# A change to a kernel

A Trainium2 kernel in raw Bass. Each change is traced through the code before it is run; then its result is given, and at the end why.

## The inputs

From the reference program:

~~~python
kernel_name = 'mk_seq_postln_d2_jaxref_r8_95e276'
~~~

The reference program's inputs, by name, type and shape:

~~~text
L0_attn_x: float32 [4, 512, 128]
L0_attn_ln_g: float32 [128]
L0_attn_ln_b: float32 [128]
L0_attn_W_h: float32 [128, 512]
L0_attn_b_h: float32 [512]
L0_attn_W_qk: float32 [128, 128]
L0_attn_b_qk: float32 [128]
L0_attn_os_gamma: float32 [4, 128]
L0_attn_os_beta: float32 [4, 128]
L0_attn_rel_emb: float32 [32, 1]
L0_attn_W_out: float32 [256, 128]
L0_attn_b_out: float32 [128]
L0_ffn_Wg: float32 [128, 8]
L0_ffn_We: float32 [8, 128, 128]
L1_attn_w_qkv: float32 [384, 128]
L1_attn_wq_map: float32 [8, 8]
L1_attn_bq_map: float32 [8]
L1_attn_wk_map: float32 [8, 8]
L1_attn_bk_map: float32 [8]
L1_attn_w_out: float32 [128, 128]
L1_ffn_bn_gamma: float32 [128]
L1_ffn_bn_beta: float32 [128]
L1_ffn_w_q: float32 [2048, 128]
L1_ffn_keys_p: float32 [8, 32, 2, 128]
L1_ffn_down: float32 [8192, 128]
L1_ffn_up: float32 [8192, 128]
~~~

## The kernel

This version passes the check below. Parts that the changes do not touch are left out, as marked.

~~~python
import itertools
from contextlib import ExitStack
import numpy as np
import concourse.bass as bass
from concourse import mybir
ALU = mybir.AluOpType
ACT = mybir.ActivationFunctionType
X = mybir.AxisListType.X
F32 = mybir.dt.float32
BF16 = mybir.dt.bfloat16
F16 = mybir.dt.float16
U32 = mybir.dt.uint32
P = 128
EPS = 1e-5
# ... lines 15 to 22 left out
def wait(eng, s, b, k=None):
    eng.wait_ge(s.h, s.at(b, s.per if k is None else k))
# ... lines 25 to 44 left out
def build(nc, x, ln_g, ln_b, W_h, b_h, W_qk, b_qk, os_gamma, os_beta, rel_emb, W_out, b_out, Wg, We,
          w_qkv, wq_map, bq_map, wk_map, bk_map, w_out, bn_gamma, bn_beta, w_q, keys_p, down, up, out):
    B, N, D = x.shape
    HID = W_h.shape[1] // 2
    EC = HID // P
    GROUP = 32
    T = N // P
    E = Wg.shape[1]
    HEADS, HD = D // wq_map.shape[0], wq_map.shape[0]
    QUADS = HEADS // 4
    NH, NK, _, KD = keys_p.shape
    K = 8
    SETS = 2 * NH
    EH = NK * NK // P
    PAIRS = T // 2
    ctx = ExitStack()
    with ctx:
        def sb(name, shape, dt=F32):
            return ctx.enter_context(nc.sbuf_tensor(name, shape, dt))
        def sem(name, per=1):
            s = Sem(ctx.enter_context(nc.semaphore(name)), per)
            return s
        psum = ctx.enter_context(nc.psum_tensor("psum", [P, 8, 512], F32))
        bank = [psum[:, i, :] for i in range(8)]
        ident = sb("ident", [P, P])
# ... lines 70 to 73 left out
        minus_half = sb("minus_half", [P, 1])
# ... lines 75 to 90 left out
        wout1, wout1_t = sb("wout1", [P, P]), sb("wout1_t", [P, P])
# ... lines 92 to 94 left out
        x3t = sb("x3t", [P, B * N])
        x3 = sb("x3", [P, B * T, P])
        bn_raw = sb("bn_raw", [P, B, 6])
# ... lines 98 to 113 left out
        def bc(ap, shape):
            return ap.broadcast_to(shape)
        shared = Shared()
        shared.B, shared.D, shared.E, shared.EC, shared.EH, shared.GROUP = B, D, E, EC, EH, GROUP
        shared.HD, shared.HEADS, shared.HID, shared.K, shared.N, shared.NH = HD, HEADS, HID, K, N, NH
        shared.NK, shared.PAIRS, shared.QUADS, shared.SETS, shared.T, shared.arrived = NK, PAIRS, QUADS, SETS, T, arrived
        shared.b_col, shared.bank, shared.bc, shared.bet, shared.bh_gate, shared.bh_v = b_col, bank, bc, bet, bh_gate, bh_v
        shared.bias_t, shared.bn_b, shared.bn_g, shared.bn_mv, shared.bn_raw, shared.bn_scale = bias_t, bn_b, bn_g, bn_mv, bn_raw, bn_scale
# ... lines 122 to 129 left out
        shared.gam, shared.ident, shared.iota_e, shared.iota_hi, shared.iota_k, shared.iota_lo = gam, ident, iota_e, iota_hi, iota_k, iota_lo
        shared.keysim, shared.map_bias, shared.minus_half, shared.out, shared.same_quad, shared.upw = keysim, map_bias, minus_half, out, same_quad, upw
        shared.wcomb, shared.we, shared.wg, shared.wh, shared.wout0, shared.wout1_t = wcomb, we, wg, wh, wout0, wout1_t
        shared.wqk, shared.x3, shared.x3t, shared.x_in, shared.xall = wqk, x3, x3t, x_in, xall
# ... lines 134 to 136 left out
def layers(nc, v):
    B, N, D, T, E, EC, HID = v.B, v.N, v.D, v.T, v.E, v.EC, v.HID
# ... lines 139 to 145 stand in the diff
    with ctx:
        def sb(name, shape, dt=F32):
            return ctx.enter_context(nc.sbuf_tensor(name, shape, dt))
        def sem(name, per=1):
            return Sem(ctx.enter_context(nc.semaphore(name)), per)
# ... lines 151 to 165 left out
        x1t = sb("x1t", [P, N])
        lsum = sb("lsum", [P, T])
        gate = sb("gate", [P, T, E])
        top, topi = sb("top", [P, T, 8]), sb("topi", [P, T, 8], U32)
        hits, chosen, kept = sb("hits", [P, 2, T, E]), sb("chosen", [P, T, E]), sb("kept", [P, T])
        wexp = sb("wexp", [P, T, E])
        z2 = sb("z2", [P, T, P])
        x2 = sb("x2", [P, T, P])
        x_stats, x_mv, x_rstd = sb("x_stats", [P, T, 6]), sb("x_mv", [P, T, 2]), sb("x_rstd", [P, T, 1])
        a_stats, a_mv, a_rstd = sb("a_stats", [P, T, 6]), sb("a_mv", [P, T, 2]), sb("a_rstd", [P, T, 1])
        x2t = sb("x2t", [P, N])
        pm = sb("pm", [P, T, 2 * HEADS, HD])
# ... lines 178 to 184 left out
        k_t = sb("k_t", [P, T, QUADS, P], F16)
        q_hi, q_lo = sb("q_hi", [P, T, QUADS, P], F16), sb("q_lo", [P, T, QUADS, P], F16)
        s_hi, s_lo = sb("s_hi", [P, 2, 4, N], F16), sb("s_lo", [P, 2, 4, N], F16)
        ident16 = sb("ident16", [P, P], F16)
        masked0 = sb("masked0", [P, 4, N])
        masked = (masked0, feat[:, 0:2].rearrange("p t i h f -> p (t i h f)").rearrange("p (g n) -> p g n", g=4))
# ... lines 191 to 197 left out
        y, yt, z3 = sb("y", [P, T, P]), sb("yt", [P, N]), sb("z3", [P, T, P])
        b_stats, b_mv, b_rstd = sb("b_stats", [P, T, 6]), sb("b_mv", [P, T, 2]), sb("b_rstd", [P, T, 1])
        ones16, bias_rows = sb("ones16", [P, P], BF16), sb("bias_rows", [P, 2, HID], BF16)
        KD, SETS, NH, NK, EH = v.KD, v.SETS, v.NH, v.NK, v.EH
# ... lines 202 to 206 left out
        keys_mm, keys_ok, down_mm, down_ok = sem("keys_mm"), sem("keys_ok"), sem("down_mm", 2), sem("down_ok", 2)
# ... lines 208 to 210 left out
        def load_run(eng, group, run):
            pos, n, first, step = run
            src = bass.AP(v.rel_emb.tensor, v.rel_emb.offset + first, [[step, n], [1, 1]])
# ... lines 214 to 217 left out
        qk_ok, gate_ok, val_ok = sem("qk_ok"), sem("gate_ok", EC), sem("val_ok", 2)
        rows_clear, rows_ok = sem("rows_clear"), sem("rows_ok")
# ... lines 220 to 223 left out
        xres_ok, x1_ok = sem("xres_ok", 2), sem("x1_ok", T)
# ... lines 225 to 231 stand in the diff
        v1_ok, vrest_ok, v2_ok, v3_ok = sem("v1_ok"), sem("vrest_ok"), sem("v2_ok"), sem("v3_ok")
# ... lines 233 to 244 stand in the diff
            @block.sync
# ... lines 246 to 277 left out
            def _(act):
# ... lines 279 to 282 left out
                def a_qk(b):
                    wait(act, qk_mm, b)
                    if b:
                        wait(act, lin_ok, b - 1)
                        wait(act, quad_ok, b - 1)
                    nc.scalar.activation(qk_t[:], bank[1][:], ACT.Silu, bias=v.bqk_col[:]).then_inc(qk_ok.h, 1)
                def a_heads(b):
                    if b:
                        wait(act, sim_mm, b - 1)
                    else:
                        arrived(act, "heads")
                    act.wait_ge(qk_ok.h, b + 1)
                    for h in (0, 2):
                        nc.scalar.activation(heads_t[:, h, :], qk_t[:], ACT.Identity, bias=v.bet[:, h:h + 1],
                                             scale=v.gam[:, h:h + 1]).then_inc(quad_ok.h, 1)
                def a_gate(b, c):
                    if b:
                        wait(act, gated_ok, b - 1)
                    wait(act, gate_mm, b, c + 1)
                    nc.scalar.activation(gate_t[:, c, :], bank[c][:], ACT.Silu, bias=v.bh_gate[:, c:c + 1])\
                        .then_inc(gate_ok.h, 1)
                def a_val(b, i):
                    act.wait_ge(val_mm.h, 2 * b + i + 1)
                    nc.scalar.activation(val[:, 2 * i:2 * i + 2, :], bank[2 + i][:].rearrange("p (t e) -> p t e", t=2),
                                         ACT.Silu).then_inc(val_ok.h, 1)
                def a_link(b):
                    wait(act, link_mm, b)
                    nc.scalar.copy(link[:].rearrange("p t d -> p (t d)"), bank[3][:]).then_inc(link_ok.h, 1)
                def a_kv(b):
                    wait(act, kv_mm, b)
                    nc.scalar.mul(kv[:], bank[0][:, 0:HID], 1.0 / N).then_inc(kv_ok.h, 1)
                def a_x1t(b):
                    wait(act, x1t_mm, b)
                    nc.scalar.copy(x1t[:], bank[0][:]).then_inc(x1t_ok.h, 1)
# ... lines 317 to 325 stand in the diff
                                   psum[:, 4 + 2 * i:6 + 2 * i, 0:2 * P]).then_inc(pm_ok.h, 1)
                def b_values(b, i):
                    wait(act, qkv_mm, b, 2 * i + 2)
                    nc.scalar.copy(values[:, 2 * i:2 * i + 2],
                                   psum[:, 4 + 2 * i:6 + 2 * i, 2 * P:3 * P].rearrange("p t (h d) -> p t h d", d=HD))\
                        .then_inc(v_ok.h, 1)
                def b_value_head(b):
                    wait(act, v_ok, b)
                    nc.scalar.copy(vparts[:, :, :, 0, 0:HD], values[:]).then_inc(v1_ok.h, 1)
# ... lines 335 to 339 left out
                def b_features(b, i):
                    tiles = slice(2 * i, 2 * i + 2)
# ... lines 342 to 346 left out
                def b_value_part(b):
                    wait(act, vrest_ok, b)
                    nc.scalar.copy(vparts[:, :, :, 1, 0:HD], vrest[:]).then_inc(v2_ok.h, 1)
                def b_transposed(b, u):
# ... lines 351 to 353 left out
                    nc.scalar.copy(k_t[:, u].rearrange("p c t -> p (c t)"), bank[q + 1]).then_inc(ft_ok.h, 1)
                def b_high_scores(b, u, groups=range(4)):
                    for g in groups:
                        wait(act, masked_ok, b, 4 * u + g + 1)
                        if u >= 2 and g == 0:
                            wait(act, num_mm, b, u - 1)
                        nc.scalar.copy(s_hi[:, u % 2, g, :], masked[u % 2][:, g, :]).then_inc(shi_ok.h, 1)
                def b_state_head(b):
                    wait(act, st_ok, b)
                    nc.scalar.copy(part[0], state_flat).then_inc(st1_ok.h, 1)
                def b_state_rest(b):
                    wait(act, st_rest, b)
                    nc.scalar.copy(part[1], state_flat).then_inc(st2_ok.h, 1)
                def b_yt(b):
                    wait(act, yt_mm, b)
# ... lines 369 to 375 stand in the diff
                load, rows = v.load, v.rows
# ... lines 377 to 400 left out
                nc.scalar.copy(ident16[:], ident[:]).then_inc(ident16_ok.h, 1)
                a_x1t(0)
# ... lines 403 to 423 stand in the diff
                        a_link(a)
# ... lines 425 to 443 left out
                        a_exp(a)
# ... lines 445 to 460 stand in the diff
                    xs = v.xall[:, T * b:T * b + T, :]
                    nc.gpsimd.tensor_tensor(xs, xs, xs, ALU.add).then_inc(xres_ok.h, 1)
# ... lines 463 to 467 left out
                def a_heads(b, h):
                    if b:
                        wait(pool, out_mm, b - 1)
                    wait(pool, qk_ok, b)
                    nc.gpsimd.tensor_scalar(heads_t[:, h, :], qk_t[:], v.gam[:, h:h + 1], v.bet[:, h:h + 1],
                                            ALU.mult, ALU.add).then_inc(lin_ok.h, 1)
                def b_negative(b, i):
                    rows = slice(4 * HEADS * i, 4 * HEADS * (i + 1))
                    wait(pool, min_ok, b, i + 1)
                    nc.gpsimd.tensor_tensor(pe_in[:, rows, 1, :], bc(pmin[:, rows].unsqueeze(2), [P, 4 * HEADS, HD]),
                                            pm[:, 2 * i:2 * i + 2].rearrange("p t h d -> p (t h) d"),
                                            ALU.subtract).then_inc(neg_ok.h, 1)
                def b_value_parts(b, i):
# ... lines 481 to 484 left out
                    else:
                        wait(pool, v2_ok, b)
                        nc.gpsimd.tensor_tensor(vparts[:, :, :, 2, 0:HD], vrest[:], vparts[:, :, :, 1, 0:HD],
                                                ALU.subtract).then_inc(v3_ok.h, 1)
                def b_low_scores(b, u, groups=range(4)):
# ... lines 490 to 495 stand in the diff
                def b_state_rest(b):
                    wait(pool, st1_ok, b)
                    nc.gpsimd.tensor_tensor(state_flat, state_flat, part[0], ALU.subtract).then_inc(st_rest.h, 1)
                def b_state_low(b):
                    wait(pool, st2_ok, b)
                    nc.gpsimd.tensor_tensor(part[2], state_flat, part[1], ALU.subtract).then_inc(st3_ok.h, 1)
# ... lines 502 to 547 left out
                a_heads(0, 3)
                a_heads(0, 1)
                a_residual(0)
                wait(pool, attn_ok, 0)
                a_residual(1)
# ... lines 553 to 567 stand in the diff
                        root(a_var, a_root, a_rstd, a, 1)
                    b_low_scores(b, 0)
                    b_low_scores(b, 1, (0, 1))
                    b_state_rest(b)
                    b_low_scores(b, 1, (2, 3))
                    b_state_low(b)
# ... lines 574 to 597 stand in the diff
                    dve.wait_ge(v.x_in[b].h, 16)
                    spread_of(lambda u: v.xall[:, T * b + u, :], x_stats, x_mv, x_rstd, x_var)
                def a_xh(b):
                    wait(dve, x_root, b)
                    normal(lambda u: v.xall[:, T * b + u, :], lambda u: xh(b, u), x_mv, x_rstd, xh_ok)
# ... lines 603 to 621 left out
                def a_x1(b):
                    wait(dve, a_root, b, 1)
# ... lines 624 to 650 left out
                def a_experts(b, p):
                    for e in range(E):
                        for t in range(2):
                            u = 2 * p + t
                            if e == 0:
# ... lines 656 to 662 stand in the diff
                                ins.then_inc(own.h, 1)
# ... lines 664 to 675 stand in the diff
                    wait(dve, pm_ok, b, i + 1)
                    nc.vector.tensor_reduce(pmin[:, rows], half, X, ALU.min).then_inc(min_ok.h, 1)
                    step(nc.vector.tensor_reduce(pmax[:, rows], half, X, ALU.max))
                    nc.vector.tensor_tensor(pe_in[:, rows, 0, :], half,
                                            bc(pmax[:, rows].unsqueeze(2), [P, 4 * HEADS, HD]),
                                            ALU.subtract).then_inc(pos_ok.h, 1)
# ... lines 682 to 690 left out
                def b_low_keys(b, i):
                    wait(dve, khi_ok, b, i + 1)
                    for u in (2 * i, 2 * i + 1):
                        nc.vector.scalar_tensor_tensor(
                            k16[:, u, :, 2 * HD:4 * HD], feat[:, u, 1, :, 0:2 * HD], FEAT_SCALE,
                            k16[:, u, :, 0:2 * HD], ALU.mult, ALU.subtract).then_inc(k16_ok.h, 1)
                def b_low_queries(b, u):
                    wait(dve, qhi_ok, b, u + 1)
                    nc.vector.scalar_tensor_tensor(
                        q_lo[:, u].rearrange("p c t -> p (c t)"), bank[4 + 2 * (u % 2)], FEAT_SCALE,
                        q_hi[:, u].rearrange("p c t -> p (c t)"), ALU.mult, ALU.subtract).then_inc(qlo_ok.h, 1)
# ... lines 702 to 713 stand in the diff
                        state[:].rearrange("p t c g f -> p (t c) g f"),
                        bank[6][:, 0:(T - 1) * HEADS * VW].rearrange("p (t g f) -> p t g f", g=4, f=VW),
                        bc(v.same_quad[:].unsqueeze(1).unsqueeze(3), [P, (T - 1) * QUADS, 4, VW]), ALU.mult))
                    for u in range(1, T - 1):
                        ins = nc.vector.tensor_tensor(state[:, u], state[:, u], state[:, u - 1], ALU.add)
                        if u < T - 2:
                            step(ins)
                    ins.then_inc(st_ok.h, 1)
                def b_summed(b, u):
                    wait(dve, num_mm, b, u + 1)
                    nc.vector.tensor_reduce(
                        sums[:, u], bank[7 - u % 2][:, 0:HEADS * 3 * VW].rearrange("p (h a f) -> p h f a", a=3, f=VW),
                        X, ALU.add).then_inc(sums_ok.h, 1)
                def b_y(b):
                    wait(dve, sums_ok, b)
                    step(nc.vector.tensor_scalar(den[:], sums[:, :, :, HD], 1e-6 * SCORE_SCALE, None, ALU.max))
                    step(nc.vector.reciprocal(den[:], den[:]))
                    nc.vector.tensor_tensor(y[:].rearrange("p t (h d) -> p t h d", d=HD), sums[:, :, :, 0:HD],
                                            bc(den[:].unsqueeze(3), [P, T, HEADS, HD]), ALU.mult)\
# ... lines 733 to 739 stand in the diff
                    spread_of(lambda u: z3[:, u, :], b_stats, b_mv, b_rstd, b_var)
                def b_x3(b):
                    wait(dve, b_root, b)
# ... lines 743 to 749 stand in the diff
                    nc.vector.tensor_copy(v.iota_k[:], iota_u[:, 0:v.K])
                    nc.vector.tensor_copy(v.iota_hi[:], bc(iota_u[:, 0:EH].unsqueeze(2), [P, EH, 2]))
                    step(nc.vector.tensor_copy(v.iota_lo[:], bc(iota_u[:].unsqueeze(2), [P, P, 2])))
# ... lines 753 to 761 left out
                def bias_parts(i, src):
# ... lines 763 to 773 left out
                    nc.vector.tensor_tensor(bias_rows[64:65, i], rest[64:65], middle[64:65], ALU.subtract)\
                        .then_inc(rows_ok.h, 1)
                    dve.wait_ge(rows_ok.h, i + 1)
# ... lines 777 to 788 left out
                def keys():
                    dve.wait_ge(keys_mm.h, 1)
                    nc.vector.tensor_copy(keys_t[:].rearrange("p a s k -> p (a s k)"), bank[6][:]).then_inc(keys_ok.h, 1)
# ... lines 792 to 815 left out
                a_shift(0)
# ... lines 817 to 836 stand in the diff
                    b_low_keys(b, 1)
# ... lines 838 to 844 left out
                    b_masked(b, 0, (0, 1))
                    if a < B:
                        a_z_spread(a)
# ... lines 848 to 879 stand in the diff
                def a_xht(b):
                    for u in range(T):
                        wait(pe, xh_ok, b, u + 1)
                        ins = nc.tensor.transpose(bank[XHT_BANK[b]][:, P * u:P * u + P], xh(b, u), ident[:])
                    ins.then_inc(xht_mm.h, 1)
# ... lines 885 to 891 stand in the diff
                        wait(pe, qk_ok, b)
                    nc.tensor.matmul(bank[c][:], v.wh[:, HID + P * c:HID + P * c + P], normed_t(b),
                                     start=True, stop=True).then_inc(gate_mm.h, 1)
                def a_val(b, i):
                    if b:
                        wait(pe, y_used, b - 1)
# ... lines 898 to 901 left out
                    if b == 0 and i == 0:
                        pe.wait_ge(rows_ok.h, 1)
# ... lines 904 to 906 left out
                def a_sim(b):
                    wait(pe, quad_ok, b)
                    wait(pe, val_ok, b)
                    for u in range(T):
                        q = slice(P * u, P * u + P)
                        ins = nc.tensor.matmul(bank[2][:, q], heads_t[:, 2, q], heads_t[:, 0, q], start=True, stop=True)
# ... lines 913 to 918 stand in the diff
                    ins.then_inc(link_mm.h, 1)
                def a_kv(b):
                    wait(pe, link_ok, b)
                    wait(pe, val_ok, b)
# ... lines 923 to 949 left out
                def a_logits(b):
                    wait(pe, x1t_ok, b)
                    for u in range(T):
                        ins = nc.tensor.matmul(bank[1][:, E * u:E * u + E], x1t[:, P * u:P * u + P], v.wg[:],
                                               start=True, stop=True)
                    ins.then_inc(logit_mm.h, 1)
                def a_experts(b, u):
# ... lines 957 to 983 stand in the diff
                                         skip_group_check=True).then_inc(qkv_mm.h, 1)
# ... lines 985 to 1014 left out
                def b_scores(b, u, halves=(0, 1)):
                    if u == 0:
# ... lines 1017 to 1028 stand in the diff
                    o, first = bank[7 - u % 2], True
                    if u == 1:
                        wait(pe, st3_ok, b)
                    elif u >= 2:
                        wait(pe, sums_ok, b, u - 1)
                    if u:
                        for c in range(QUADS):
                            at = 4 * 3 * VW * c
                            for q in (q_hi, q_lo):
                                nc.tensor.matmul(o[:, at:at + 4 * 3 * VW], q[:, u, c, :],
# ... lines 1039 to 1045 stand in the diff
                            at = 3 * VW * h
                            nc.tensor.matmul(o[:, at:at + 2 * VW], s_lo[:, u % 2, g, q],
# ... lines 1048 to 1054 left out
                def b_z3(b):
                    wait(pe, y_ok, b)
                    for u in range(T):
                        ins = nc.tensor.transpose(bank[6][:, P * u:P * u + P], y[:, u, :], ident[:])
# ... lines 1059 to 1071 stand in the diff
                    for i in range(2):
# ... lines 1073 to 1075 left out
                def combine():
# ... lines 1077 to 1081 left out
                    nc.tensor.transpose(bank[5][:, 3 * P:4 * P], v.wout1[:], ident[:]).then_inc(comb_mm.h, 1)
# ... lines 1083 to 1147 left out
                a_qk(1)
# ... lines 1149 to 1168 stand in the diff
                        a_outt(a, 0)
# ... lines 1170 to 1178 left out
                    if a < B:
# ... lines 1180 to 1208 stand in the diff
    B, N, T, NH, NK, K, SETS, EH = v.B, v.N, v.T, v.NH, v.NK, v.K, v.SETS, v.EH
    bank, ident, bc, arrived = v.bank, v.ident, v.bc, v.arrived
# ... lines 1211 to 1221 left out
    with ctx:
        def sb(name, shape, dt=F32):
            return ctx.enter_context(nc.sbuf_tensor(name, shape, dt))
        def sem(name, per=1):
            return Sem(ctx.enter_context(nc.semaphore(name)), per)
# ... lines 1227 to 1255 left out
        stats, mv, rstd = sb("stats4", [P, 2, 6]), sb("mv4", [P, 2, 2, 2]), sb("rstd4", [P, 2, 2, 1])
# ... lines 1257 to 1267 left out
        out_mm, var_ok, rstd_ok, shift_ok = sem("out4_mm"), sem("var4_ok"), sem("rstd4_ok"), sem("shift4_ok")
        o4_ok, stored = sem("o4_ok"), (sem("stored0", 16), sem("stored1", 16))
        own = sem("dve_own4", 0)
        with nc.Block() as block:
# ... lines 1272 to 1280 left out
            def _(pool):
# ... lines 1282 to 1302 left out
                def root(p):
                    wait(pool, var_ok, p)
                    nc.gpsimd.tensor_tensor(rstd[:, p % 2], rstd[:, p % 2],
                                            bc(v.minus_half[:].unsqueeze(1), [P, 2, 1]), ALU.pow).then_inc(rstd_ok.h, 1)
                    pool.wait_ge(rstd_ok.h, p + 1)
                    nc.gpsimd.tensor_tensor(shift4[:, p % 2], shift4[:, p % 2], rstd[:, p % 2], ALU.mult)\
                        .then_inc(shift_ok.h, 1)
# ... lines 1310 to 1326 left out
            def _(act):
# ... lines 1328 to 1372 left out
                def normal(p):
                    act.wait_ge(shift_ok.h, p + 1)
                    if p >= 2:
                        wait(act, stored[p % 2], p // 2 - 1)
                    for t in range(2):
                        ins = nc.scalar.activation(o4[:, p % 2, t], bank[0][:, P * t:P * t + P], ACT.Identity,
                                                   bias=shift4[:, p % 2, t], scale=rstd[:, p % 2, t])
                    ins.then_inc(o4_ok.h, 1)
# ... lines 1381 to 1660 left out
~~~

## The check

Each version is built for the chip and then run in the instruction-level simulator with its race detector on. The run must end, and the outputs must be finite and agree with the reference within bounds. A version can fail by a data race, a semaphore race, a deadlock, NaN or inf, wrong values, a read of memory that it has not written, or a refusal by the build. The simulator fills memory that was never written with NaN and refuses most reads of bytes that still belong to an earlier tile. The race detector takes semaphore waits and drains, with what follows from them, as order. Queue order serves between TensorE's matmuls and transposes, except in the row-tile case below; on another engine it does not order a compute instruction's write after an earlier compute instruction's read, whatever the distance. It also counts as data races, when nothing orders them, two engines on one PSUM bank and 32-partition quadrant, reads included; two matmuls from different row tiles of one tiling mode into one bank and quadrant; and two Pool instructions in which different Q7 cores both read or both write the same 16 partitions, the cores being counted from each operand's start partition. A wait on an engine's compute instruction covers its earlier compute instructions. Most reads of SBUF or PSUM bytes last written under another tensor's name are refused, padding included.

## Change 1, to the kernel above

~~~diff
--- before.py
+++ after.py
@@ -139,7 +139,8 @@
     HEADS, HD, QUADS, GROUP = v.HEADS, v.HD, v.QUADS, v.GROUP
     bank, psum, ident, bc, arrived = v.bank, v.psum, v.ident, v.bc, v.arrived
     VW = HD + 1
-    Y_BANK = (2, 0, 4, 2)
+    Y_BANK = ((2, 0, 4, 2),) + ((2, 0, 0, 2),) * (B - 1)
+    S_BANK = ((4, 5, 4, 5),) * (B - 1) + ((4, 5, 0, 1),)
     OUTT_BANK = (1, 2)
     XHT_BANK = (0, 7, 7, 7)
     ctx = ExitStack()
@@ -225,7 +226,7 @@
         x1t_mm, x1t_ok, logit_mm = sem("x1t_mm"), sem("x1t_ok"), sem("logit_mm")
         top_ok, shift_ok, found_ok, exp_ok = sem("top_ok"), sem("shift_ok"), sem("found_ok"), sem("exp_ok")
         y_mm, y_used, x2_ok = sem("y_mm", T), sem("y_used", T), sem("x2_ok", T)
-        x2t_mm, x2t_ok = sem("x2t_mm"), sem("x2t_ok")
+        x2t_mm, x2t_ok = sem("x2t_mm", 2), sem("x2t_ok", 2)
         qkv_mm, pm_ok, v_ok = sem("qkv_mm", T), sem("pm_ok", 2), sem("v_ok", 2)
         min_ok, neg_ok = sem("min_ok", 2), sem("neg_ok", 2)
         pos_ok, fexp_ok, feat_ok = sem("pos_ok", 2), sem("fexp_ok", 2), sem("feat_ok", 2)
@@ -233,12 +234,12 @@
         twice_ok, khi_ok, k16_ok = sem("twice_ok", 2), sem("khi_ok", 2), sem("k16_ok", T)
         ft_mm, qlo_ok, qhi_ok, ft_ok = sem("ft_mm", T), sem("qlo_ok", T), sem("qhi_ok", T), sem("ft_ok", T)
         a_mm, masked_ok, shi_ok, slo_ok = sem("a_mm", 4 * T), sem("masked_ok", 4 * T), sem("shi_ok", 4 * T), sem("slo_ok", 4 * T)
-        sums_ok = sem("sums_ok", T)
+        sums_ok, slo_last_ok = sem("sums_ok", T), sem("slo_last_ok")
         st1_ok, st_rest, st2_ok, st3_ok = sem("st1_ok"), sem("st_rest"), sem("st2_ok"), sem("st3_ok")
         st_mm, st_ok, num_mm, y_ok = sem("st_mm"), sem("st_ok"), sem("num_mm", T), sem("y_ok")
         yt_mm, yt_ok, z3_mm, z3_ok = sem("yt_mm"), sem("yt_ok"), sem("z3_mm"), sem("z3_ok")
         x3_ok, x3t_mm, x3t_ok, bn_ok = sem("x3_ok", T), sem("x3t_mm"), sem("x3t_ok"), sem("bn_ok")
-        a_var, a_root = sem("a_var", 2), sem("a_root", 2)
+        a_var, a_root = sem("a_var", 3), sem("a_root", 3)
         b_var, b_root = sem("b_var"), sem("b_root")
         own = sem("dve_own", 0)
         with nc.Block() as block:
@@ -317,9 +318,10 @@
                 def a_exp(b):
                     wait(act, shift_ok, b)
                     nc.scalar.activation(gate[:], gate[:], ACT.Exp).then_inc(exp_ok.h, 1)
-                def b_x2t(b):
-                    wait(act, x2t_mm, b)
-                    nc.scalar.copy(x2t[:], bank[7][:]).then_inc(x2t_ok.h, 1)
+                def b_x2t(b, p):
+                    half = slice(2 * P * p, 2 * P * p + 2 * P)
+                    act.wait_ge(x2t_mm.h, 2 * b + p + 1)
+                    nc.scalar.copy(x2t[:, half], bank[7][:, half]).then_inc(x2t_ok.h, 1)
                 def b_maps(b, i):
                     act.wait_ge(qkv_mm.h, T * b + 2 * i + 2)
                     nc.scalar.copy(pm[:, 2 * i:2 * i + 2].rearrange("p t h d -> p t (h d)"),
@@ -369,7 +371,7 @@
                     nc.scalar.copy(yt[:], bank[6]).then_inc(yt_ok.h, 1)
                 def b_x3t(b):
                     wait(act, x3t_mm, b)
-                    nc.scalar.copy(v.x3t[:, N * b:N * b + N], bank[6][:]).then_inc(x3t_ok.h, 1)
+                    nc.scalar.copy(v.x3t[:, N * b:N * b + N], bank[3][:]).then_inc(x3t_ok.h, 1)
                 def key_products():
                     act.wait_ge(keysim_mm.h, 2)
                     nc.scalar.copy(v.keysim[:].rearrange("p s k -> p (s k)"), bank[6][:]).then_inc(keys_ok.h, 1)
@@ -403,21 +405,25 @@
                 a_exp(0)
                 a_qk(1)
                 a_heads(1)
+                b_x2t(0, 0)
                 key_products()
+                b_maps(0, 0)
                 act.wait_ge(pads.h, 2)
                 for s in range(1, B + 1):
                     a, b = s, s - 1
                     if a < B:
+                        if b > 0:
+                            a_qk(a)
+                            a_heads(a)
                         a_val(a, 0)
                         a_gate(a, 0)
                         a_val(a, 1)
-                    b_x2t(b)
+                    b_x2t(b, 1)
+                    if a < B:
+                        a_gate(a, 1)
+                    b_maps(b, 1)
                     if b > 0:
                         b_x3t(b - 1)
-                    b_maps(b, 0)
-                    b_maps(b, 1)
-                    if a < B:
-                        a_gate(a, 1)
                     b_exp(b, 0)
                     b_values(b, 0)
                     if a < B:
@@ -445,16 +451,17 @@
                     b_state_rest(b)
                     b_high_scores(b, 2)
                     b_high_scores(b, 3)
+                    if a < B:
+                        b_x2t(a, 0)
+                        b_maps(a, 0)
                     b_yt(b)
-                    if a + 1 < B:
-                        a_qk(a + 1)
-                        a_heads(a + 1)
                 b_x3t(B - 1)
             @block.gpsimd
             def _(pool):
-                def root(var_ok, root_ok, rstd, b, k):
+                def root(var_ok, root_ok, rstd, b, k, tiles=slice(0, T)):
                     wait(pool, var_ok, b, k)
-                    nc.gpsimd.tensor_tensor(rstd[:], rstd[:], bc(v.minus_half[:].unsqueeze(1), [P, T, 1]), ALU.pow)\
+                    nc.gpsimd.tensor_tensor(rstd[:, tiles], rstd[:, tiles],
+                                            bc(v.minus_half[:].unsqueeze(1), [P, tiles.stop - tiles.start, 1]), ALU.pow)\
                         .then_inc(root_ok.h, 1)
                 def a_residual(b):
                     wait(pool, xh_ok, b)
@@ -490,6 +497,8 @@
                     if u == 0 and b + 1 < B:
                         pool.wait_ge(x1_ok.h, T * (b + 2))
                     for g in groups:
+                        if b == B - 1 and g >= 2:
+                            continue
                         wait(pool, shi_ok, b, 4 * u + g + 1)
                         nc.gpsimd.tensor_tensor(s_lo[:, u % 2, g, :], masked[u % 2][:, g, :], s_hi[:, u % 2, g, :],
                                                 ALU.subtract).then_inc(slo_ok.h, 1)
@@ -553,15 +562,18 @@
                 a_residual(2)
                 a_residual(3)
                 root(a_var, a_root, a_rstd, 0, 1)
-                root(a_var, a_root, a_rstd, 0, 2)
+                for p in range(2):
+                    root(a_var, a_root, a_rstd, 0, 2 + p, slice(2 * p, 2 * p + 2))
                 for s in range(1, B + 1):
                     a, b = s, s - 1
+                    b_negative(b, 0)
+                    if b > 0:
+                        root(b_var, b_root, b_rstd, b - 1, 1)
                     if a < B:
                         a_heads(a, 3)
-                    b_negative(b, 0)
+                    b_negative(b, 1)
                     if a < B:
                         a_heads(a, 1)
-                    b_negative(b, 1)
                     b_value_parts(b, 0)
                     b_value_parts(b, 1)
                     if a < B:
@@ -574,24 +586,25 @@
                     b_low_scores(b, 2)
                     b_low_scores(b, 3)
                     if a < B:
-                        root(a_var, a_root, a_rstd, a, 2)
-                    root(b_var, b_root, b_rstd, b, 1)
+                        for p in range(2):
+                            root(a_var, a_root, a_rstd, a, 2 + p, slice(2 * p, 2 * p + 2))
+                root(b_var, b_root, b_rstd, B - 1, 1)
             @block.vector
             def _(dve):
                 def step(ins):
                     ins.then_inc(own.h, 1)
                     own.seen += 1
                     dve.wait_ge(own.h, own.seen)
-                def spread_of(src, stats, mv, rstd, var_ok):
-                    for u in range(T):
+                def spread_of(src, stats, mv, rstd, var_ok, tiles=slice(0, T)):
+                    for u in range(tiles.start, tiles.stop):
                         ins = nc.vector.bn_stats(stats[:, u, :], src(u))
                     step(ins)
-                    for u in range(T):
+                    for u in range(tiles.start, tiles.stop):
                         ins = nc.vector.bn_aggr(mv[:, u, :], stats[:, u, :])
                     step(ins)
-                    nc.vector.tensor_scalar(rstd[:], mv[:, :, 1:2], EPS, None, ALU.add).then_inc(var_ok.h, 1)
-                def normal(src, dst, mv, rstd, done):
-                    for u in range(T):
+                    nc.vector.tensor_scalar(rstd[:, tiles], mv[:, tiles, 1:2], EPS, None, ALU.add).then_inc(var_ok.h, 1)
+                def normal(src, dst, mv, rstd, done, tiles=slice(0, T)):
+                    for u in range(tiles.start, tiles.stop):
                         nc.vector.tensor_scalar(dst(u), src(u), mv[:, u, 0:1], rstd[:, u, :], ALU.subtract, ALU.mult)\
                             .then_inc(done.h, 1)
                 def a_spread(b):
@@ -656,7 +669,7 @@
                                 wait(dve, y_mm, b, u + 1)
                             else:
                                 dve.wait_ge(own.h, own.seen - (0 if e == E - 1 and t == 1 else 1))
-                            src = bank[Y_BANK[u] + e // 4][:, P * (e % 4):P * (e % 4) + P]
+                            src = bank[Y_BANK[b][u] + e // 4][:, P * (e % 4):P * (e % 4) + P]
                             ins = nc.vector.scalar_tensor_tensor(z2[:, u, :], src, wexp[:, u, e:e + 1],
                                                                  (z2 if e else x1)[:, u, :], ALU.mult, ALU.add)
                             if e < E - 1:
@@ -664,12 +677,12 @@
                                 own.seen += 1
                             else:
                                 ins.then_inc(y_used.h, 1)
-                def a_z2(b):
-                    wait(dve, y_used, b)
-                    spread_of(lambda u: z2[:, u, :], a_stats, a_mv, a_rstd, a_var)
-                def a_x2(b):
-                    wait(dve, a_root, b, 2)
-                    normal(lambda u: z2[:, u, :], lambda u: x2[:, u, :], a_mv, a_rstd, x2_ok)
+                def a_z2(b, p):
+                    wait(dve, y_used, b, 2 * p + 2)
+                    spread_of(lambda u: z2[:, u, :], a_stats, a_mv, a_rstd, a_var, slice(2 * p, 2 * p + 2))
+                def a_x2(b, p):
+                    wait(dve, a_root, b, 2 + p)
+                    normal(lambda u: z2[:, u, :], lambda u: x2[:, u, :], a_mv, a_rstd, x2_ok, slice(2 * p, 2 * p + 2))
                 def b_maps(b, i):
                     rows = slice(4 * HEADS * i, 4 * HEADS * (i + 1))
                     half = pm[:, 2 * i:2 * i + 2].rearrange("p t h d -> p (t h) d")
@@ -702,12 +715,19 @@
                 def b_masked(b, u, groups=range(4)):
                     for g in groups:
                         wait(dve, a_mm, b, 4 * u + g + 1)
-                        if u >= 2:
+                        if u >= 2 and b < B - 1:
                             wait(dve, slo_ok, b, 4 * (u - 2) + g + 1)
+                        elif u >= 2 and g < 2:
+                            wait(dve, slo_ok, b, 2 * (u - 2) + g + 1)
                         nc.vector.tensor_tensor(
                             masked[u % 2][:, g, :].rearrange("p (c t) -> p c t", c=QUADS),
-                            bank[4 + g % 2].rearrange("p (c t) -> p c t", c=QUADS),
+                            bank[S_BANK[b][g]].rearrange("p (c t) -> p c t", c=QUADS),
                             bc(v.causal[:].unsqueeze(1), [P, QUADS, P]), ALU.mult).then_inc(masked_ok.h, 1)
+                def b_low_scores(u):
+                    for g in (2, 3):
+                        wait(dve, shi_ok, B - 1, 4 * u + g + 1)
+                        nc.vector.tensor_tensor(s_lo[:, u % 2, g, :], masked[u % 2][:, g, :], s_hi[:, u % 2, g, :],
+                                                ALU.subtract).then_inc(slo_last_ok.h, 1)
                 def b_states(b):
                     wait(dve, st_mm, b)
                     step(nc.vector.tensor_tensor(
@@ -733,7 +753,7 @@
                         .then_inc(y_ok.h, 1)
                 def b_z3(b):
                     wait(dve, z3_mm, b)
-                    nc.vector.tensor_tensor(z3[:], x2[:], bank[7].rearrange("p (t d) -> p t d", t=T), ALU.add)\
+                    nc.vector.tensor_tensor(z3[:], x2[:], bank[6].rearrange("p (t d) -> p t d", t=T), ALU.add)\
                         .then_inc(z3_ok.h, 1)
                 def b_z3_spread(b):
                     wait(dve, z3_ok, b)
@@ -743,7 +763,7 @@
                     normal(lambda u: z3[:, u, :], lambda u: v.x3[:, T * b + u, :], b_mv, b_rstd, x3_ok)
                 def b_moments(b):
                     wait(dve, x3t_ok, b)
-                    nc.vector.bn_stats(v.bn_raw[:, b, :], bank[6][:]).then_inc(bn_ok.h, 1)
+                    nc.vector.bn_stats(v.bn_raw[:, b, :], v.x3t[:, N * b:N * b + N]).then_inc(bn_ok.h, 1)
                 def tables():
                     dve.wait_ge(consts.h, 1)
                     nc.vector.tensor_copy(v.iota_e[:], iota_u[:, 0:E])
@@ -817,20 +837,26 @@
                 keys()
                 a_choice(0)
                 a_experts(0, 0)
+                a_z2(0, 0)
+                a_x2(0, 0)
                 a_experts(0, 1)
-                a_z2(0)
-                a_x2(0)
+                a_z2(0, 1)
                 for s in range(1, B + 1):
                     a, b = s, s - 1
+                    b_maps(b, 0)
+                    a_x2(b, 1)
                     if b > 0:
-                        b_moments(b - 1)
-                    b_maps(b, 0)
+                        b_z3(b - 1)
+                        b_z3_spread(b - 1)
+                        b_x3(b - 1)
                     b_maps(b, 1)
                     b_features(b, 0)
                     if a < B:
                         a_attn(a)
                     b_low_keys(b, 0)
                     b_features(b, 1)
+                    if b > 0:
+                        b_moments(b - 1)
                     b_low_queries(b, 0)
                     if a < B:
                         a_gated(a, 0)
@@ -848,32 +874,40 @@
                     b_masked(b, 0, (2, 3))
                     if a < B:
                         a_x1(a)
-                    b_masked(b, 1, (0, 1))
-                    b_states(b)
-                    b_masked(b, 1, (2, 3))
-                    if a < B:
+                        b_masked(b, 1, (0, 1))
+                        b_states(b)
+                        b_masked(b, 1, (2, 3))
                         a_shift(a)
-                    b_masked(b, 2, (0, 1))
-                    if a < B:
+                        b_masked(b, 2, (0, 1))
                         a_choice(a)
-                    b_masked(b, 2, (2, 3))
-                    b_summed(b, 0)
-                    b_masked(b, 3)
-                    b_summed(b, 1)
-                    if a < B:
+                        b_masked(b, 2, (2, 3))
+                        b_summed(b, 0)
+                        b_masked(b, 3)
+                        b_summed(b, 1)
                         a_experts(a, 0)
-                    b_summed(b, 2)
-                    b_summed(b, 3)
-                    b_y(b)
-                    if a < B:
+                        a_z2(a, 0)
+                        b_summed(b, 2)
+                        b_summed(b, 3)
+                        a_x2(a, 0)
+                        b_y(b)
                         a_experts(a, 1)
-                    b_z3(b)
-                    if a < B:
-                        a_z2(a)
-                    b_z3_spread(b)
-                    if a < B:
-                        a_x2(a)
-                    b_x3(b)
+                        a_z2(a, 1)
+                    else:
+                        b_low_scores(0)
+                        b_masked(b, 1)
+                        b_states(b)
+                        b_low_scores(1)
+                        b_masked(b, 2)
+                        b_low_scores(2)
+                        b_summed(b, 0)
+                        b_masked(b, 3)
+                        b_low_scores(3)
+                        for u in range(1, T):
+                            b_summed(b, u)
+                        b_y(b)
+                b_z3(B - 1)
+                b_z3_spread(B - 1)
+                b_x3(B - 1)
                 b_moments(B - 1)
             @block.tensor
             def _(pe):
@@ -885,7 +919,7 @@
                 def a_qk(b):
                     wait(pe, normed_ok, b)
                     if b:
-                        wait(pe, y_used, b - 1, 2)
+                        wait(pe, y_used, b - 1, 2 if b == 1 else T)
                     nc.tensor.matmul(bank[1][:], v.wqk[:], normed_t(b), start=True, stop=True).then_inc(qk_mm.h, 1)
                 def a_gate(b, c):
                     if c:
@@ -913,6 +947,8 @@
                     ins.then_inc(sim_mm.h, 1)
                 def a_link(b):
                     wait(pe, lin_ok, b, 1)
+                    if b >= 2:
+                        wait(pe, x3t_ok, b - 2)
                     for u in range(T):
                         q = slice(P * u, P * u + P)
                         ins = nc.tensor.transpose(bank[3][:, q], heads_t[:, 3, q], ident[:])
@@ -957,27 +993,33 @@
                     if u == 1:
                         pe.wait_ge(found_ok.h, b + 1)
                     elif u == 2 and b:
-                        wait(pe, masked_ok, b - 1)
+                        wait(pe, y_used, b, 2)
                     elif u == 3:
                         wait(pe, y_used, b, 1)
                     for k in range(2):
-                        ins = nc.tensor.matmul(bank[Y_BANK[u] + k][:], x1t[:, P * u:P * u + P],
+                        ins = nc.tensor.matmul(bank[Y_BANK[b][u] + k][:], x1t[:, P * u:P * u + P],
                                                v.we[:, 4 * k:4 * k + 4, :].rearrange("p e m -> p (e m)"),
                                                start=True, stop=True)
                     ins.then_inc(y_mm.h, 1)
-                def b_x2t(b):
-                    for u in range(T):
+                def b_x2t(b, p):
+                    if b and p == 0:
+                        wait(pe, sums_ok, b - 1, 3)
+                    for u in (2 * p, 2 * p + 1):
                         wait(pe, x2_ok, b, u + 1)
                         ins = nc.tensor.transpose(bank[7][:, P * u:P * u + P], x2[:, u, :], ident[:])
                     ins.then_inc(x2t_mm.h, 1)
-                def b_qkv(b):
-                    wait(pe, x2t_ok, b)
-                    for u in range(T):
-                        if u == 2 and b:
-                            wait(pe, x3t_ok, b - 1)
-                            wait(pe, bn_ok, b - 1)
-                        if u == 0 and b == 0:
-                            pe.wait_ge(rows_ok.h, 2)
+                def b_qkv(b, p):
+                    pe.wait_ge(x2t_ok.h, 2 * b + p + 1)
+                    if p == 0 and b:
+                        wait(pe, masked_ok, b - 1)
+                    elif p == 0:
+                        wait(pe, y_used, 0)
+                        pe.wait_ge(rows_ok.h, 2)
+                    elif b:
+                        wait(pe, z3_ok, b - 1)
+                    else:
+                        pe.wait_ge(keys_ok.h, 2)
+                    for u in (2 * p, 2 * p + 1):
                         nc.tensor.matmul(bank[4 + u][:, 0:3 * P], x2t[:, P * u:P * u + P], v.wcomb[:],
                                          start=True, stop=False, skip_group_check=True)
                         nc.tensor.matmul(bank[4 + u][:, 0:2 * P], ones16[:], bias_rows[:, 1], start=False, stop=True,
@@ -1017,12 +1059,13 @@
                         wait(pe, ft_ok, b, 3)
                         wait(pe, qlo_ok, b, 3)
                     for g in (2 * i + j for i in halves for j in range(2)):
-                        if 4 * u + g >= 2:
-                            wait(pe, masked_ok, b, 4 * u + g - 1)
+                        banks = len(set(S_BANK[b]))
+                        if 4 * u + g >= banks:
+                            wait(pe, masked_ok, b, 4 * u + g - banks + 1)
                         r = slice(32 * g, 32 * g + 32)
                         for c in range(QUADS):
                             for q in (q_hi, q_lo):
-                                ins = nc.tensor.matmul(bank[4 + g % 2][:, P * c:P * c + P], k_t[r, u, c, :],
+                                ins = nc.tensor.matmul(bank[S_BANK[b][g]][:, P * c:P * c + P], k_t[r, u, c, :],
                                                        q[r, u, c, :], start=(q is q_hi), stop=(q is q_lo))
                         ins.then_inc(a_mm.h, 1)
                 def b_numerators(b, u):
@@ -1039,7 +1082,11 @@
                                                  state_parts[:, u - 1, c].rearrange("p g a f -> p (g a f)"),
                                                  start=first, stop=False, skip_group_check=True)
                                 first = False
-                    wait(pe, slo_ok, b, 4 * u + 4)
+                    if b < B - 1:
+                        wait(pe, slo_ok, b, 4 * u + 4)
+                    else:
+                        wait(pe, slo_ok, b, 2 * u + 2)
+                        pe.wait_ge(slo_last_ok.h, 2 * u + 2)
                     for g in range(4):
                         for c in range(QUADS):
                             h, q = 4 * c + g, slice(P * c, P * c + P)
@@ -1059,13 +1106,15 @@
                     ins.then_inc(yt_mm.h, 1)
                     wait(pe, yt_ok, b)
                     for u in range(T):
-                        ins = nc.tensor.matmul(bank[7][:, P * u:P * u + P], yt[:, P * u:P * u + P], v.wout1_t[:],
+                        ins = nc.tensor.matmul(bank[6][:, P * u:P * u + P], yt[:, P * u:P * u + P], v.wout1_t[:],
                                                start=True, stop=True)
                     ins.then_inc(z3_mm.h, 1)
                 def b_x3t(b):
+                    if b + 2 < B:
+                        wait(pe, val_ok, b + 2)
                     for u in range(T):
                         wait(pe, x3_ok, b, u + 1)
-                        ins = nc.tensor.transpose(bank[6][:, P * u:P * u + P], v.x3[:, T * b + u, :], ident[:])
+                        ins = nc.tensor.transpose(bank[3][:, P * u:P * u + P], v.x3[:, T * b + u, :], ident[:])
                     ins.then_inc(x3t_mm.h, 1)
                 def spread_maps():
                     arrived(pe, "l1")
@@ -1149,20 +1198,23 @@
                 key_products(1)
                 pe.wait_ge(ident16_ok.h, 1)
                 wait(pe, normed_ok, 3)
+                b_x2t(0, 0)
+                b_qkv(0, 0)
                 for s in range(1, B + 1):
                     a, b = s, s - 1
                     if a < B:
+                        if b > 0:
+                            a_qk(a)
                         a_val(a, 0)
                         a_gate(a, 0)
                         a_val(a, 1)
-                    b_x2t(b)
+                    b_x2t(b, 1)
+                    if a < B:
+                        a_gate(a, 1)
+                    b_qkv(b, 1)
                     if b > 0:
                         b_x3t(b - 1)
-                    else:
-                        pe.wait_ge(keys_ok.h, 2)
-                    b_qkv(b)
-                    if a < B:
-                        a_gate(a, 1)
+                    if a < B:
                         a_sim(a)
                         a_link(a)
                         a_kv(a)
@@ -1180,29 +1232,32 @@
                         a_out(a)
                     b_scores(b, 0)
                     b_products(b)
-                    b_scores(b, 1, (0,))
-                    if a < B:
+                    if a < B:
+                        b_scores(b, 1, (0,))
                         a_x1t(a)
-                    b_scores(b, 1, (1,))
-                    if a < B:
+                        b_scores(b, 1, (1,))
                         a_logits(a)
-                    b_scores(b, 2, (0,))
-                    b_numerators(b, 0)
-                    if a < B:
+                        b_scores(b, 2, (0,))
+                        b_numerators(b, 0)
                         a_experts(a, 0)
                         a_experts(a, 1)
-                    b_scores(b, 2, (1,))
-                    b_scores(b, 3, (0,))
-                    b_numerators(b, 1)
-                    b_scores(b, 3, (1,))
-                    b_numerators(b, 2)
-                    if a < B:
+                        b_scores(b, 2, (1,))
+                        b_scores(b, 3, (0,))
+                        b_numerators(b, 1)
+                        b_scores(b, 3, (1,))
+                        b_numerators(b, 2)
+                        b_numerators(b, 3)
                         a_experts(a, 2)
-                    b_numerators(b, 3)
-                    if a < B:
                         a_experts(a, 3)
-                    if a + 1 < B:
-                        a_qk(a + 1)
+                        b_x2t(a, 0)
+                        b_qkv(a, 0)
+                    else:
+                        b_scores(b, 1)
+                        b_scores(b, 2)
+                        b_numerators(b, 0)
+                        b_scores(b, 3)
+                        for u in range(1, T):
+                            b_numerators(b, u)
                     b_z3(b)
                 b_x3t(B - 1)
 def peer(nc, v):
~~~

### Trace

1. Diff, hunk by hunk:
   - Y_BANK becomes per layer; S_BANK is new (banks 4, 5, and 0, 1 in the last layer).
   - x2t_mm and x2t_ok count 2 a layer, a_var and a_root count 3; slo_last_ok is new.
   - Activation: b_x2t copies half of bank 7; b_x3t reads bank 3; a_qk, a_heads, b_x2t and b_maps change place.
   - Pool: root takes a tile range; b_low_scores skips g 2 and 3 in the last layer; the roots change place.
   - Vector: spread_of and normal take a tile range; a_z2 and a_x2 run per pair; b_masked reads S_BANK; b_low_scores is new; b_z3 reads bank 6; b_moments reads x3t; b_z3, b_z3_spread and b_x3 move to the next trip.
   - Tensor: a_qk, a_link, a_experts, b_x2t, b_qkv, b_scores, b_numerators, b_z3 and b_x3t get new waits, banks and places.
   XHT_BANK and `wait(pe, normed_ok, 3)` show B = 4; `b_summed` u=0..3 and bank width 512 show T = 4.

2. Split x2t. Does PE write bank 7's second half while Activation copies the first? PE issues b_x2t(b,0), b_qkv(b,0), then b_x2t(b,1). The middle one has `pe.wait_ge(x2t_ok.h, 2 * b + p + 1)`, so for b=1 x2t_ok reaches 3, after the first copy, before the second half is written. Closed. b_x2t(b,0) also needs bank 7 free of numerators: those use 7-u%2, so u=0 and 2, and `wait(pe, sums_ok, b - 1, 3)` covers summed(2). Closed.

3. b_qkv. p=0 writes banks 4 and 5: `wait(pe, masked_ok, b - 1)` is the full 16 of the previous layer; for b=0, `wait(pe, y_used, 0)` is 4, covering Y_BANK[0][2]=4. p=1 writes banks 6 and 7: z3_ok(b-1) frees bank 6, and x2t_ok 2b+2 frees bank 7. For b=0 keys_ok 2 covers the Activation read of bank 6. Closed.

4. Roots and variances. For layer 1 the counts are a_var 4, 5, 6: first norm, pair 0, pair 1. Pool waits 1*3+1, then +2, +3, and a_x2(1,p) waits 3+2+p. The counts agree.

5. Last layer's score banks. Is bank 0 or 1 still read? Layer 3's Y data were read by Vector before x2, and b_x2t(3,·) waits x2_ok, so the scores come later by semaphore. Row tile g=2 stays alone in bank 0 and g=3 in bank 1; with banks=4 the reuse wait is masked_ok 4u+g-3, the previous tile of the same g. Closed.

6. masked WAR on Vector in the last layer. b_low_scores(0) reads masked[0] g=2; b_masked(2) g=2 overwrites it. It waits a_mm 11, whose matmul waited masked_ok 7, which is b_masked(1) g=2, issued after b_low_scores(0). A wait on an engine's compute instruction covers its earlier compute instructions. Closed. s_lo at u=2 is rewritten after shi_ok, which followed Activation's num_mm wait for u-2. slo_ok counts 2 per u there, and `2 * u + 2` matches. Closed.

7. Does the first trip hang? Vector: a_experts(1,0), a_z2(1,0), summed 2 and 3, a_x2(1,0), b_y(0), a_experts(1,1), a_z2(1,1). PE: numerators(3), experts 2 and 3, b_x2t(1,0), b_qkv(1,0), b_z3(0). Experts(1,2) waits y_used for the first pair, which Vector supplies before a_x2; Activation runs b_x2t(1,0) and b_maps(1,0) before b_yt(0). Pool's root for pair 0 follows its b_low_scores(3). No cycle appears among the printed lines.

8. x2, with b_z3 moved. One buffer only: `x2 = sb("x2", [P, T, P])`. Vector reads it in `nc.vector.tensor_tensor(z3[:], x2[:], bank[6]...` for the residual. Trip s=1 (a=1, b=0): a_x2(1,0) writes x2[:,0:2] with layer 1's values. Trip s=2 (b=1): b_maps(1,0), then a_x2(1,1) writes x2[:,2:4], then b_z3(0) reads all of x2. Does b_z3(0) still need layer 0's x2? Yes, z3 of batch 0 is x2 plus the projected y of batch 0. Previously b_z3(b) stood ahead of a_x2(a). Now all four tiles have been overwritten by batch 1's, so the values for batch 0 are wrong, and likewise for batches 1 and 2.

9. Is the read in b_z3(0) at least ordered after the writes of a_x2(1,1)? The only wait is `wait(dve, z3_mm, b)` with b=0, count 1. PE increments it at the end of b_z3(0), in trip s=1. Before that PE waited x2_ok up to 1*4+2=6 through b_x2t(1,0), so a_x2(1,0) is covered. PE waits for x2_ok 7 and 8 only in b_x2t(1,1), issued in trip s=2 after b_z3(0). a_x2(1,1) increments x2_ok, yet Vector never waits for it, and `normal` has no `step`. So the writes of x2[:,2:4] and the read that follows them on Vector have no semaphore between them. The Trainium skill's Vector page states that the DRAIN does not make a same-engine read-after-write safe. Elsewhere this kernel uses `step` or an own wait for just such pairs. This is an unordered write and read of SBUF, on every schedule.

10. Remaining places. x3t into bank 3: a_link waits x3t_ok(b-2) and b_x3t waits val_ok(b+2), alternating with the values and link uses of bank 3. b_moments reads SBUF x3t after x3t_ok, so the removed bn_ok wait is not needed for bank 6. pm rewritten early by b_maps(a,0) depends on b_exp's waits, whose lines are left out.

11. Forecast: the first fault met should be the unordered pair a_x2(1,1) and b_z3(0) on x2[:,2:4] in the second trip, which the race detector should report during the run. The wrong residual values of step 8 would show only at the comparison of outputs, so they rank second.

Verdict before the run: it fails with a data race (chance of passing: 3 in 100).

### Result

The version failed with a data race.

~~~text
RaceCondition: Single-core race (core 0)
READ(x2) without proper synchronization with prior op WRITE(x2) which is DVE instruction #291, but this READ is only synchronized with DVE instructions through #289.
Prior Instruction I-1329 : DVE TensorScalarPtr wait:S[a_root]>=6 out=[dt.float32@x2_set+256:[[512, 128], [1, 128]]] in=[dt.float32@z2_set+256:[[512, 128], [1, 128]], dt.float32@a_mv_set+4:[[8, 128], [1, 1]], dt.float32@a_rstd_set+2:[[4, 128], [1, 1]]] op0=AluOpType.subtract reverse0=False op1=AluOpType.mult reverse1=False apply_transpose=False is_tensor_scalar_addr=False is_scalar_tensor_tensor=False is_tensor_tensor_scan=False negate_second_output=False  update:S[x2_ok]++1
Current Instruction I-1332 : DVE TensorTensor wait:S[z3_mm]>=1 out=[dt.float32@z3_set:[[512, 128], [1, 512]]] in=[dt.float32@x2_set:[[512, 128], [1, 512]], dt.float32@psum_set+3072:[[4096, 128], [1, 512]]] op=AluOpType.add  update:S[z3_ok]++1
~~~

## Trying a fix

Step 9 found it: I-1329 is a_x2(1,1), DVE #291, and I-1332 is b_z3(0), covered only through #289. A wait alone would leave step 8's overwritten values. Each batch needs its own x2; its rows of x3 stay free until b_x3.

~~~diff
--- before.py
+++ after.py
@@ -172,5 +172,5 @@
         wexp = sb("wexp", [P, T, E])
         z2 = sb("z2", [P, T, P])
-        x2 = sb("x2", [P, T, P])
+        x2 = v.x3
         x_stats, x_mv, x_rstd = sb("x_stats", [P, T, 6]), sb("x_mv", [P, T, 2]), sb("x_rstd", [P, T, 1])
         a_stats, a_mv, a_rstd = sb("a_stats", [P, T, 6]), sb("a_mv", [P, T, 2]), sb("a_rstd", [P, T, 1])
@@ -683,5 +683,5 @@
                 def a_x2(b, p):
                     wait(dve, a_root, b, 2 + p)
-                    normal(lambda u: z2[:, u, :], lambda u: x2[:, u, :], a_mv, a_rstd, x2_ok, slice(2 * p, 2 * p + 2))
+                    normal(lambda u: z2[:, u, :], lambda u: x2[:, T * b + u, :], a_mv, a_rstd, x2_ok, slice(2 * p, 2 * p + 2))
                 def b_maps(b, i):
                     rows = slice(4 * HEADS * i, 4 * HEADS * (i + 1))
@@ -754,5 +754,5 @@
                 def b_z3(b):
                     wait(dve, z3_mm, b)
-                    nc.vector.tensor_tensor(z3[:], x2[:], bank[6].rearrange("p (t d) -> p t d", t=T), ALU.add)\
+                    nc.vector.tensor_tensor(z3[:], x2[:, T * b:T * b + T, :], bank[6].rearrange("p (t d) -> p t d", t=T), ALU.add)\
                         .then_inc(z3_ok.h, 1)
                 def b_z3_spread(b):
@@ -1007,5 +1007,5 @@
                     for u in (2 * p, 2 * p + 1):
                         wait(pe, x2_ok, b, u + 1)
-                        ins = nc.tensor.transpose(bank[7][:, P * u:P * u + P], x2[:, u, :], ident[:])
+                        ins = nc.tensor.transpose(bank[7][:, P * u:P * u + P], x2[:, T * b + u, :], ident[:])
                     ins.then_inc(x2t_mm.h, 1)
                 def b_qkv(b, p):
~~~

b_z3(b) reads its own batch's rows; z3_mm follows PE's waits for all four x2_ok counts of that batch. b_x3 overwrites them only after z3_ok and b_root, and z3_mm covers the transposes' reads. No count changes and no space is added. The risks are a left-out line that uses x2 or x3 otherwise, and a later fault that the first hid, such as in the last layer's banks or the early pm copy. Passing is likelier than not. Chance of passing: 77 in 100.

The patched version passed the check.

The run confirms that each batch's own rows of `x3` cure both the race and the lost residual in the simulator; the patched version was not run on a chip. No wait is added, so no overlap or part of the change is given up. That those rows "stay free until b_x3" was a guess at left-out lines; the pass shows only that no other use of them clashes with `x2`. "Each batch needs its own x2" says too much: by the printed lines two sets used in turn would also serve, since `b_z3(b)` and the `z3_ok` wait of `b_z3_spread(b)` stand before `a_x2(b + 2, 0)`. The "last layer's banks" of the try are the last batch's.

## Why change 1 failed

The check's rule decides: queue order does not order accesses on Vector; a semaphore wait or a drain must. By the Trainium skill's Vector page a same-engine read after a write likewise needs more than the DRAIN.

Before the change, `b_z3(b)` preceded `a_x2(a)`, and the `z3_ok` wait in `b_z3_spread` parted them.

On a chip batches 0, 1 and 2 would come out wrong even in perfect order (not run).

The trace in hindsight. Step 9 decided it, by counting which `x2_ok` increments stand behind `z3_mm`. Steps 1, 3 to 6 and 8 say layer where the index `b` counts batches, the first dimension of `x`.

Step 10 is wrong that the early rewrite of `pm` hangs on the left-out waits of `b_exp`. For the printed readers of `pm`, printed waits order it. Before `b_maps(a, 0)` Activation waits for `st_rest`, which Pool raises after both of its `b_negative(b, ...)`, and for the last `masked_ok` of batch `b`, which Vector raises after both of its `b_maps(b, ...)`.

To carry over. When a consumer in a software-pipelined loop is moved to a later trip, check whether the next batch's producer of the same single buffer now runs before it, and list the waits that the move drops.
